# A change to a kernel

A Trainium2 kernel in raw Bass. Each change is traced through the code before it is run; then its result is given, and at the end why.

## The inputs

From the reference program:

~~~python
kernel_name = 'mk_seq_postln_d4_jaxref_r8_9b6edc'
~~~

The reference program's inputs, by name, type and shape:

~~~text
L0_attn_hidden_states: float32 [2, 512, 512]
L0_attn_w_qkv: float32 [768, 512]
L0_attn_b_qkv: float32 [768]
L0_attn_w_dense: float32 [512, 512]
L0_attn_b_dense: float32 [512]
L0_ffn_Wq: float32 [64, 512]
L0_ffn_Wr: float32 [48, 64]
L0_ffn_aux_keys: float32 [128, 64]
L0_ffn_aux_values: float32 [128, 512]
L0_ffn_Wvd: float32 [32, 512]
L0_ffn_Wvu: float32 [512, 32]
L0_ffn_Wu1: float32 [128, 512]
L0_ffn_bu1: float32 [128]
L0_ffn_Wu2: float32 [1, 128]
L0_ffn_bu2: float32 [1]
L0_ffn_gate_w1: float32 []
L0_ffn_gate_bias: float32 []
L0_ffn_log_rel: float32 [128]
L1_attn_Wq: float32 [4096, 512]
L1_attn_Wk: float32 [1024, 512]
L1_attn_Wv: float32 [1024, 512]
L1_attn_Wo: float32 [512, 4096]
L1_ffn_Wg: float32 [1376, 512]
L1_ffn_Wu: float32 [1376, 512]
L1_ffn_Wd: float32 [512, 1376]
L1_ffn_ag: float32 [1376]
L1_ffn_au: float32 [1376]
L1_ffn_ad: float32 [512]
L2_attn_Wq: float32 [512, 512]
L2_attn_bq: float32 [512]
L2_attn_Wk: float32 [512, 512]
L2_attn_bk: float32 [512]
L2_attn_Wv: float32 [512, 512]
L2_attn_bv: float32 [512]
L2_attn_Wo: float32 [512, 512]
L2_attn_bo: float32 [512]
L2_ffn_gate_w: float32 [8, 512]
L2_ffn_base_w: float32 [512, 512]
L2_ffn_base_b: float32 [512]
L2_ffn_lora_A: float32 [8, 16, 512]
L2_ffn_lora_B: float32 [8, 512, 16]
L3_attn_wq: float32 [512, 512]
L3_attn_wk: float32 [512, 128]
L3_attn_wv: float32 [512, 128]
L3_attn_wo: float32 [512, 512]
L3_ffn_w1q: float32 [1376, 128]
L3_ffn_a1: float32 [2, 512]
L3_ffn_b1: float32 [1376, 2]
L3_ffn_w3q: float32 [1376, 128]
L3_ffn_a3: float32 [2, 512]
L3_ffn_b3: float32 [1376, 2]
L3_ffn_w2q: float32 [512, 344]
L3_ffn_a2: float32 [2, 1376]
L3_ffn_b2: float32 [512, 2]
~~~

## The kernel

This version passes the check below. Parts that the changes do not touch are left out, as marked.

~~~python
from contextlib import ExitStack
import numpy as np
import concourse.bass as bass
from concourse import mybir
F32 = mybir.dt.float32
BF16 = mybir.dt.bfloat16
F32R = mybir.dt.float32r
U32 = mybir.dt.uint32
ALU = mybir.AluOpType
ACT = mybir.ActivationFunctionType
AX = mybir.AxisListType
P = 128
NB = 2
T = 512
NT = T // P
D = 512
NC = D // P
# ... lines 18 to 29 left out
M3 = 12
class Signal:
    batch = 0
    def __init__(self, sem, name, per=0):
        self.sem, self.name, self.per, self.total = sem, name, per, 0
    def at(self, n):
        return Signal.batch * self.per + n
# ... lines 37 to 42 left out
        self.both = both
    def __getitem__(self, key):
        return self.both[(key[0], Signal.batch) + key[1:]]
class Share:
    def __init__(self, whole, before):
        self.whole, self.sem, self.before = whole, whole.sem, before
    def at(self, n):
        return self.before + n
class Steps:
    def __init__(self, eng, sig):
        self.eng, self.sig, self.n = eng, sig, 0
    def done(self, ins):
        self.n += 1
        ins.then_inc(self.sig.sem, 1)
        return self.n
    def wait(self, n=None):
        self.eng.wait_ge(self.sig.sem, self.n if n is None else n)
    def link(self, ins):
        self.done(ins)
        self.wait()
def build(nc, d, out):
    ctx = ExitStack()
    sigs = {}
    def sig(name, per=0):
        sigs[name] = Signal(ctx.enter_context(nc.semaphore(name)), name, per)
        return sigs[name]
    def sb(name, shape, dt=F32, where=None):
        return (where or ctx).enter_context(nc.sbuf_tensor(name, shape, dt))
    with ctx:
        PS = ctx.enter_context(nc.psum_tensor("PS", [P, 8, 512], F32))
        XBB = sb("XBB", [P, NB, NT, D])
        XTT = sb("XTT", [P, NB, NC, T])
        XB, XT = PerBatch(XBB), PerBatch(XTT)
# ... lines 76 to 83 left out
        S = sb("S", [P, 2, D])
# ... lines 85 to 93 left out
        WB = sb("WB", [P, 5120])
        XLs = ExitStack()
# ... lines 96 to 98 left out
        XLs.close()
        WC = sb("WC", [P, 4640])
        S_const = sig("const_loaded")
        S_w0, S_w0o, S_w2, S_w3 = sig("w0_loaded"), sig("w0o_loaded"), sig("w2_loaded"), sig("w3_loaded")
        S_f0, S_b2, S_f2, S_f3 = sig("f0_w_loaded"), sig("b2_loaded"), sig("f2_w_loaded"), sig("f3_w_loaded")
        S_x = [sig("x%d_loaded" % b) for b in range(NB)]
        S_xT = [sig("xT%d_loaded" % b) for b in range(NB)]
        S_bar = sig("stage_done")
        S_store = sig("x_stored")
        S_step = sig("vector_step")
# ... lines 109 to 114 left out
        start = sig("constants_ready")
# ... lines 116 to 123 left out
            def gpsimd(self, pool):
                pass
        TAIL = "y_ready var_ready rstd_ready x_ready xt_psum_ready xt_ready".split()
        s_tail = {k: sig("tail_" + k) for k in TAIL}
        class Tail(Stage):
            def __init__(self, b, y_tile=None, y_done=None, mul=None, add=None, times=1.0,
# ... lines 130 to 132 left out
                self.XB, self.XT = XBB[:, b], XTT[:, b]
                self.y, self.y_done, self.mul, self.add_t, self.last = y_tile, y_done, mul, add, last
# ... lines 135 to 139 left out
                self.s_y, self.s_v, self.s_r, self.s_x, self.s_tp, self.s_t = [
# ... lines 141 to 150 left out
            def tensor(self, pe):
                for t in range(NT + 2):
                    if t < NT and self.y:
                        if t >= 2 and not self.banks:
                            pe.wait_ge(self.s_v.sem, self.s_v.at(t - 1))
                        self.y(pe, t, PS[:, self.y_bank(t), :]).then_inc(self.s_y.sem, 1)
# ... lines 157 to 165 left out
            def mean(self, dve, st, t, y):
                src = S[:, t % 2, :]
                self.slot_free(dve, t)
                if y is not None:
                    if self.y:
                        dve.wait_ge(self.s_y.sem, self.s_y.at(t + 1))
# ... lines 172 to 175 left out
                    if self.mul is not None:
                        st.link(dve.tensor_tensor(src, y, self.mul, ALU.mult))
                        y = src
                    st.link(dve.scalar_tensor_tensor(src, self.XB[:, t, :], self.times, y, ALU.mult, ALU.add))
                    if self.add_t is not None:
                        st.link(dve.tensor_tensor(src, src, self.add_t, ALU.add))
                else:
                    src = self.XB[:, t, :]
                st.link(dve.bn_stats(stat[:, t % 2, :], src))
                st.link(dve.bn_aggr(mv[:, t % 2, :], stat[:, t % 2, :]))
                dve.tensor_scalar(ve[:, t % 2, :], mv[:, t % 2, 1:2], EPS, None, ALU.add)\
                   .then_inc(self.s_v.sem, 1)
            def finish(self, dve, u):
                dve.wait_ge(self.s_r.sem, self.s_r.at(u + 1))
                src = S[:, u % 2, :] if self.y or self.y_done else self.XB[:, u, :]
                dve.tensor_scalar(self.XB[:, u, :], src, mv[:, u % 2, 0:1], rstd[:, u % 2, :],
                                  ALU.subtract, ALU.mult).then_inc(self.s_x.sem, 1)
# ... lines 193 to 200 left out
            def root(self, pool, t):
                pool.wait_ge(self.s_v.sem, self.s_v.at(t + 1))
                self.slot_free(pool, t)
                pool.tensor_tensor(rstd[:, t % 2, :], ve[:, t % 2, :], halfneg[:, :], ALU.pow)\
                    .then_inc(self.s_r.sem, 1)
            def gpsimd(self, pool):
                for t in range(NT):
                    self.root(pool, t)
            def take(self, act, t, ps):
                act.wait_ge(self.s_tp.sem, self.s_tp.at(t + 1))
                act.copy(self.XT[:, :, t * P:(t + 1) * P], ps.rearrange("p (c q) -> p c q", c=NC))\
# ... lines 212 to 215 left out
        L1 = ExitStack()
# ... lines 217 to 227 left out
        VH = sb("VH", [P, 3, P], F32R, L1)
        VL = sb("VL", [P, 3, P], F32R, L1)
        qF = sb("qF", [P, 3, P], F32, L1)
        qH = sb("qH", [P, 3, 384], F32R, L1)
        qL = sb("qL", [P, 3, 384], F32R, L1)
        RA = sb("RA", [P, 3, T], F32, L1)
        RB = sb("RB", [P, 2, T], F32, L1)
        PR = sb("PR", [P, 2, SCOLS], F32, L1)
        PTF = sb("PTF", [P, P], F32, L1)
        PTH = sb("PTH", [P, 10, P], F32R, L1)
        PTL = sb("PTL", [P, 10, P], F32R, L1)
        OTH = sb("OTH", [P, GQ, T], F32R, L1)
        OTL = sb("OTL", [P, GQ, T], F32R, L1)
        NX = sb("NX", [P, 2, NT], F32, L1)
        SM = sb("SM", [P, 2, NT], F32, L1)
        RCP = sb("RCP", [P, 2, NT], F32, L1)
# ... lines 244 to 249 stand in the diff
            for t in range(NT):
                st.done(dve.bn_stats(VST[:, NT * b + t, :], XBB[:, b, t, :]))
            st.wait()
            for t in range(NT):
                dve.bn_aggr(VV[:, NT * b + t, :], VST[:, NT * b + t, :]).then_inc(s_lv.sem, 1)
        A16 = ExitStack()
        KQ = sb("KQ", [P, 48, T], BF16, A16)
        PB = sb("PB", [P, PBS, T], F32, A16)
        CTX = sb("CTX", [P, 2, NT, P], F32, A16)
        OT = sb("OT", [P, T], F32, A16)
        HI = sb("HI", [P, 3, T], BF16, A16)
        MID = sb("MID", [P, 3, T], BF16, A16)
        LOW = sb("LOW", [P, 3, T], BF16, A16)
        REST = sb("REST", [P, 2, T], F32, A16)
        NM = sb("NM", [P, 2, 16], F32, A16)
# ... lines 265 to 268 left out
        A16.close()
# ... lines 270 to 275 left out
        s16 = {k: sig("a16_" + k) for k in (
# ... lines 277 to 279 left out
            "ctxT_psum ctxT_ready biased").split()}
        class Attention16(Stage):
            def __init__(self, W, Wo, nkv, scale, loaded, cols=None, vbias=None, rope=False, bo=None,
# ... lines 283 to 285 left out
                self.cols, self.vbias, self.rope, self.bo = cols, vbias, rope, bo
# ... lines 287 to 314 left out
            def rows(self, m):
                share = self.on["rows%d_loaded" % (m % 3)]
# ... lines 317 to 326 left out
            def bias(self, m, p=slice(0, P)):
                b, kind, i = self.chunks[m]
                n = i if kind == "q" else 4 + i
                return self.cols[p, n:n + 1]
            def bank(self, m):
                return self.banks[m] if m < self.each else AUX
            def project(self, pe, m, c):
                on = self.on
                b, kind, i = self.chunks[m]
                at = P * i + (D if kind == "k" else 0)
# ... lines 337 to 348 left out
                x = pe.matmul(PS[:, self.bank(m), :], self.W[:, c, at:at + P], XTT[:, b, c, :],
# ... lines 350 to 354 left out
            def project_v(self, pe, b, t, c):
                on, n = self.on, self.nkv * HD
                at = D + n
# ... lines 358 to 361 left out
                x = pe.matmul(ps, XTT[:, b, c, t * P:(t + 1) * P], self.W[:, c, at:at + n],
# ... lines 363 to 367 left out
            def scores(self, pe, G, a):
# ... lines 369 to 376 left out
                if a == 0 and G % 2 == 0:
                    k, q = self.row_chunks(G)
                    pe.wait_ge(*self.rows(k))
                    pe.wait_ge(*self.rows(q))
# ... lines 381 to 384 left out
                for j, h in enumerate(range(first, last)):
# ... lines 386 to 424 left out
            def pv(self, pe, G, part):
                on, b = self.on, G // GROUPS
                if part == 0 and G == 0:
# ... lines 428 to 430 left out
                elif part == 0:
# ... lines 432 to 434 left out
                if part == 0 and G % GROUPS == 0:
                    pe.wait_ge(on["v_ready"].sem, on["v_ready"].at((b + 1) * (NT if self.wide else 1)))
                pe.wait_ge(on["probs_ready"].sem, on["probs_ready"].at(10 * G + (4, 8, 10)[part]))
                for j in ((0,), (1, 3), (2,))[part]:
# ... lines 439 to 457 left out
            def out_part(self, pe, b, t, c, bank):
                on = self.on
                pe.wait_ge(on["ctxT_ready"].sem, on["ctxT_ready"].at(NC * b + c + 1))
                return pe.matmul(PS[:, bank, :], XTT[:, b, c, t * P:(t + 1) * P], self.Wo[:, c, :],
# ... lines 462 to 464 left out
            def aside(self, pe, s, k):
# ... lines 466 to 478 left out
                if 0 <= t < NT and k >= 7:
# ... lines 480 to 483 left out
                    if k == 9:
                        x.then_inc(self.tails[0].s_y.sem, 1)
                        self.aux = self.tails[0].s_v.sem, self.tails[0].s_v.at(t + 1)
# ... lines 487 to 490 left out
            def tensor(self, pe):
# ... lines 492 to 519 left out
                for s in range(last):
                    more = s + 2 < last
                    for k in range(10):
                        self.scoresT(pe, s, k)
                        self.aside(pe, s, k)
                        if more and k in (0, 1, 2, 5, 6, 7):
                            self.scores(pe, s + 2, (0, 1, 2, 5, 6, 7).index(k))
# ... lines 527 to 534 left out
                        if not more and k in (1, 4, 6, 9):
                            t = (1, 4, 6, 9).index(k)
# ... lines 537 to 541 left out
                for part in range(3):
                    self.pv(pe, last - 1, part)
# ... lines 544 to 554 left out
            def take(self, dve, m):
# ... lines 556 to 561 left out
                if self.rope:
                    x = dve.tensor_tensor(REST[:, m % 2, :], ROT[:, m % 2, :], HI[:, m % 3, :], ALU.subtract)
                elif self.cols is None:
                    x = dve.tensor_tensor(REST[:, m % 2, :], ps, HI[:, m % 3, :], ALU.subtract)
                else:
                    x = dve.scalar_tensor_tensor(REST[:, m % 2, :], ps, self.bias(m), HI[:, m % 3, :],
                                                 ALU.add, ALU.subtract)
                x.then_inc(s16["rest_ready"].sem, 1)
            def turn(self, dve, m):
# ... lines 571 to 574 left out
                lo, hi = slice(0, 64), slice(64, P)
                dve.scalar_tensor_tensor(ROT_A[:, m % 2, :], ps, self.bias(m), rope_cos, ALU.add, ALU.mult)
                dve.scalar_tensor_tensor(ROT_B[lo, m % 2, :], ps[hi], self.bias(m, hi), rope_sin[hi],
                                         ALU.add, ALU.mult)
                dve.scalar_tensor_tensor(ROT_B[hi, m % 2, :], ps[lo], self.bias(m, lo), rope_sin[lo],
                                         ALU.add, ALU.mult).then_inc(s16["turned"].sem, 1)
# ... lines 581 to 696 left out
            def low(self, pool, m):
                on = self.on
                pool.wait_ge(on["mid_ready"].sem, on["mid_ready"].at(m + 1))
                pool.tensor_tensor(LOW[:, m % 3, :], REST[:, m % 2, :], MID[:, m % 3, :], ALU.subtract)\
                    .then_inc(s16["lo_ready"].sem, 1)
            def split_max(self, pool, G):
# ... lines 703 to 709 left out
                pool.tensor_tensor(NMR[:, :], nm, n3[:, 0, :], ALU.subtract).then_inc(s16["max_step"].sem, 1)
# ... lines 711 to 772 left out
            def high(self, act, m):
                on = self.on
                if self.rope:
                    act.wait_ge(on["rotated"].sem, on["rotated"].at(m + 1))
                else:
                    act.wait_ge(on["proj_psum"].sem, on["proj_psum"].at(m + 1))
                if m >= 3:
                    act.wait_ge(*self.rows(m - 3))
                if self.rope:
                    x = act.copy(HI[:, m % 3, :], ROT[:, m % 2, :])
                elif self.cols is None:
                    x = act.copy(HI[:, m % 3, :], PS[:, self.bank(m), :])
                else:
                    x = act.activation(HI[:, m % 3, :], PS[:, self.bank(m), :], ACT.Identity, bias=self.bias(m))
                x.then_inc(s16["hi_ready"].sem, 1)
            def middle(self, act, m):
                on = self.on
                act.wait_ge(on["rest_ready"].sem, on["rest_ready"].at(m + 1))
                act.copy(MID[:, m % 3, :], REST[:, m % 2, :]).then_inc(s16["mid_ready"].sem, 1)
# ... lines 792 to 807 left out
            def take_ctx(self, act, C, bank):
# ... lines 809 to 814 left out
                act.copy(XTT[:, b, c, :], PS[:, bank, :]).then_inc(s16["ctxT_ready"].sem, 1)
            def take_out(self, act, G):
                on = self.on
                act.wait_ge(on["pv_ready"].sem, on["pv_ready"].at(3 * G + 3))
                act.copy(OT[:, :], PS[:, 7, :]).then_inc(s16["outT_ready"].sem, 1)
# ... lines 820 to 882 left out
            def load_rows(self, sp, m):
# ... lines 884 to 893 left out
                rows = s16["rows%d_loaded" % (m % 3)]
                sp.wait_ge(on["mid_ready"].sem, on["mid_ready"].at(m + 1))
                for r in (4, 5) if kind == "q" else (1, 5):
                    sp.dma_start(KQ[r:SR:6, a:a + 8, :], MID[:, m % 3, :]).then_inc(rows.sem, 16)
                sp.wait_ge(on["lo_ready"].sem, on["lo_ready"].at(m + 1))
                r = 3 if kind == "q" else 0
                sp.dma_start(KQ[r:SR:6, a:a + 8, :], LOW[:, m % 3, :]).then_inc(rows.sem, 16)
            def high_rows(self, eng, m):
# ... lines 902 to 905 left out
                rows = s16["rows%d_loaded" % (m % 3)]
                eng.wait_ge(on["hi_ready"].sem, on["hi_ready"].at(m + 1))
                for r in (0, 1, 2) if kind == "q" else (2, 3, 4):
                    eng.dma_start(KQ[r:SR:6, a:a + 8, :], HI[:, m % 3, :]).then_inc(rows.sem, 16)
# ... lines 910 to 961 left out
        class Ffn0(Stage):
# ... lines 963 to 974 left out
            def tensor(self, pe):
# ... lines 976 to 1009 left out
                for n in range(NB * NT + 2):
                    if n < NB * NT:
# ... lines 1012 to 1014 left out
                        if t >= 2:
                            pe.wait_ge(self.tails[b].s_v.sem, self.tails[b].s_v.at(t - 1))
                        self.y_tile(pe, b, t).then_inc(self.tails[b].s_y.sem, 1)
# ... lines 1018 to 1033 left out
            def scalar(self, act):
# ... lines 1035 to 1051 left out
                for b in range(NB):
                    act.wait_ge(f0["wT_psum"].sem, b + 1)
                    act.copy(W0T[:, b, :], PS[:, 3, :]).then_inc(f0["wT_ready"].sem, 1)
# ... lines 1055 to 1060 left out
            def gpsimd(self, pool):
                a1.low(pool, 0, "a")
                self.tails[0].gpsimd(pool)
                for t in range(NT):
                    self.tails[1].root(pool, t)
                    if t == 2:
                        a1.x_low(pool, 0, (0,))
                a1.x_low(pool, 0, (1, 2, 3))
# ... lines 1069 to 1149 left out
        class Attention1(Stage):
# ... lines 1151 to 1183 left out
            def scores(self, pe, n, i):
# ... lines 1185 to 1192 left out
                if i < 3:
                    rows, keys = slice((2 - i) * P, (3 - i) * P), slice(0, w)
# ... lines 1195 to 1301 left out
            def rope_low(self, pool, p):
                x, hi, lo = self.high_part(p)
                pool.wait_ge(s1["rope_hi"].sem, p + 1)
                pool.tensor_tensor(lo, x, hi.bitcast(F32), ALU.subtract).then_inc(s1["rope"].sem, 1)
# ... lines 1306 to 1309 left out
            def low_pT(self, dve, n, i):
# ... lines 1311 to 1314 left out
                dve.tensor_tensor(PTL[:, at, :], PS[:, 4 + i % 2, 0:m * P].rearrange("p (j q) -> p j q", q=P),
                                  PTH[:, at, :].bitcast(F32), ALU.subtract).then_inc(s1["pT"].sem, 1)
# ... lines 1317 to 1333 left out
            def add(self, dve, u):
                for t in range(NT):
                    dve.wait_ge(s1["y"].sem, 4 * u + t + 1)
                    x = XBB[:, u % NB, t, :]
                    dve.tensor_tensor(x, PS[:, 6 + t % 2, :], x, ALU.add).then_inc(s1["added"].sem, 1)
# ... lines 1339 to 1393 left out
            def copy_pT(self, act, n, i):
# ... lines 1395 to 1400 left out
                act.copy(PTH[:, t:t + 3 * m - 2:3, :], ps[:, 0:m, :]).then_inc(s1["pT_hi"].sem, 1)
            def high_o(self, act, n):
# ... lines 1403 to 1405 left out
                act.copy(OTH[:, n % GQ, :], PS[:, 6, :]).then_inc(s1["oT_hi"].sem, 1)
            def rope_high(self, act, p):
                x, hi, _ = self.high_part(p)
                act.wait_ge(s1["sum"].sem, p + 1)
                act.copy(hi, x).then_inc(s1["rope_hi"].sem, 1)
            def high(self, act, g, which):
                if which == "a":
                    act.wait_ge(s1["a_loaded"].sem, 16 * (g + 1))
                    if g:
                        act.wait_ge(s1["proj"].sem, 5 * (NB * g - 1) + 2)
                    act.copy(A1H[:, :, :], A1[:, :, 0:256]).then_inc(s1["a_hi"].sem, 1)
                elif which == "b":
                    act.wait_ge(s1["b_loaded"].sem, 16 * (g + 1))
                    if g:
                        act.wait_ge(s1["proj"].sem, 5 * NB * g)
                    act.copy(B1H[:, :, :], B1).then_inc(s1["b_hi"].sem, 1)
                else:
                    act.wait_ge(s1["wo_loaded"].sem, 16 * (g + 1))
                    if g:
                        act.wait_ge(s1["y"].sem, 4 * NB * g)
                    act.copy(Wo1H[:, :, :], Wo1).then_inc(s1["wo_hi"].sem, 1)
            def x_high(self, act, b):
                for c in range(NC):
                    act.copy(XH[b][:, c, :], XTT[:, b, c, :]).then_inc(s1_xh.sem, 1)
# ... lines 1430 to 1478 left out
            def sum(self, pool, p):
# ... lines 1480 to 1495 left out
                pool.tensor_tensor(a[:, upper], a[:, upper], b[:, upper], ALU.add).then_inc(s1["sum"].sem, 1)
            def low(self, pool, g, which):
                if which == "a":
                    pool.wait_ge(s1["a_hi"].sem, g + 1)
                    pool.tensor_tensor(A1L[:, :, :], A1[:, :, 0:256], A1H[:, :, :].bitcast(F32), ALU.subtract)\
                        .then_inc(s1["a_lo"].sem, 1)
                elif which == "b":
                    pool.wait_ge(s1["b_hi"].sem, g + 1)
                    pool.tensor_tensor(B1L[:, :, :], B1, B1H[:, :, :].bitcast(F32), ALU.subtract)\
                        .then_inc(s1["b_lo"].sem, 1)
                else:
                    pool.wait_ge(s1["wo_hi"].sem, g + 1)
                    pool.tensor_tensor(Wo1L[:, :, :], Wo1, Wo1H[:, :, :].bitcast(F32), ALU.subtract)\
                        .then_inc(s1["wo_lo"].sem, 1)
            def gpsimd(self, pool):
                self.low(pool, 0, "b")
                for p in range(3):
                    self.sum(pool, p)
                    self.rope_low(pool, p)
                self.x_low(pool, 1)
                for n in range(GQ * NU):
                    u, h = divmod(n, GQ)
                    if self.parts(n):
                        self.low(pool, *self.parts(n))
                    for i in range(NT):
                        pool.wait_ge(s1["recip"].sem, 4 * n + i + 1)
                        pr = PR[:, n % 2, OFF[NT - 1 - i]:OFF[NT - 1 - i] + (NT - i) * P]
                        pool.tensor_scalar(pr, pr, RCP[:, n % 2, i:i + 1], 1.0, ALU.mult, ALU.mult)\
                            .then_inc(s1["norm"].sem, 1)
                        if n and i == 1:
                            for p in self.ready(n - 1):
                                self.rope_low(pool, p)
                    ahead = 5 * u + (3, 4, 6, 7)[h]
                    if ahead < 5 * NU:
                        self.sum(pool, ahead)
                    if h == 1 and u + 1 < NU:
                        self.sum(pool, 5 * u + 5)
                    if n >= GQ * NU - 2:
                        for t in range(2):
                            self.tails[0].root(pool, 2 * (n - (GQ * NU - 2)) + t)
                f1s[0].low(pool, 0)
                f1s[0].begin_gpsimd(pool)
                self.tails[1].gpsimd(pool)
# ... lines 1539 to 1560 left out
        F1 = ExitStack()
# ... lines 1562 to 1570 left out
        F1.close()
        H1 = WB[:, 3072:4096].rearrange("p (s n) -> p s n", s=2)
        AD = WB[:, 4096:4608]
        f1 = {k: sig("f1_" + k) for k in (
            "scales_loaded w0 w1 w2 w3 x_hi x_lo w_hi w_lo gu_psum silu h h_hi h_lo down").split()}
# ... lines 1576 to 1582 left out
        def gated(pe, m, gate, up):
            for b, pairs in ((m % 2, gate), (2 + m % 2, up)):
                for i, (w, x) in enumerate(pairs):
                    ins = pe.matmul(PS[:, b, :], w, x, start=(i == 0), stop=(i == len(pairs) - 1))
            return ins
        M = NB * M1
        class Ffn1(Stage):
# ... lines 1590 to 1593 left out
            def gate_up(self, pe, m):
                b = m // M1
                high, low = WHs[m], WLs[m]
                if m >= 2:
                    pe.wait_ge(f1["h"].sem, m - 1)
                pe.wait_ge(f1["w_hi"].sem, m + 1)
                for kind, (w, x) in enumerate(((high, XH2), (high, XL2), (low, XH2))):
                    if kind == 2:
                        pe.wait_ge(f1["w_lo"].sem, m + 1)
# ... lines 1603 to 1610 left out
                ins.then_inc(f1["gu_psum"].sem, 1)
            def down(self, pe, m):
                high, low = WHs[m][:, 1024:1536], WLs[m][:, 1024:1536]
                pe.wait_ge(f1["h_lo"].sem, m + 1)
                for t in range(NT):
                    if m == M1:
                        pe.wait_ge(self.tails[0].s_t.sem, self.tails[0].s_t.at(t + 1))
                    rows = slice(t * P, (t + 1) * P)
                    for i, (h, w) in enumerate(((HH, high), (HL, high), (HH, low))):
                        x = pe.matmul(PS[:, 4 + t, :], h[:, m % 2, rows], w,
# ... lines 1621 to 1644 left out
            def high(self, act, m):
                act.wait_ge(f1["w%d" % (m % RING)].sem, 16 * (m // RING + 1))
                if m > RING:
                    act.wait_ge(f1["down"].sem, m - RING + 1)
                act.copy(WHs[m], f1w[m % RING]).then_inc(f1["w_hi"].sem, 1)
            def scalar(self, act):
                self.high(act, 1)
                act.wait_ge(f1["scales_loaded"].sem, 32)
                for m in range(M):
                    act.wait_ge(f1["gu_psum"].sem, m + 1)
                    if m >= 2:
                        act.wait_ge(f1["h"].sem, m - 1)
                    act.activation(SG[:, m % 2, :], PS[:, m % 2, :], ACT.Silu, scale=AGU[:, 0, m % M1:m % M1 + 1])\
                       .then_inc(f1["silu"].sem, 1)
# ... lines 1659 to 1664 left out
                    act.copy(HH[:, m % 2, :], H1[:, m % 2, :]).then_inc(f1["h_hi"].sem, 1)
                    if m + 2 < M:
                        self.high(act, m + 2)
# ... lines 1668 to 1672 left out
            def begin_scalar(self, act):
                for c in range(NC):
                    act.copy(XH2[0][c], XTT[:, 0, c, :]).then_inc(f1["x_hi"].sem, 1)
            def begin_gpsimd(self, pool):
                for c in range(NC):
                    pool.wait_ge(f1["x_hi"].sem, c + 1)
                    pool.tensor_tensor(XL2[0][c], XTT[:, 0, c, :], XH2[0][c].bitcast(F32), ALU.subtract)\
                        .then_inc(f1["x_lo"].sem, 1)
            def split_x(self, dve, b, c):
                dve.tensor_copy(XH2[b][c], XTT[:, b, c, :]).then_inc(f1["x_hi"].sem, 1)
                dve.wait_ge(f1["x_hi"].sem, NC * b + c + 1)
                dve.tensor_tensor(XL2[b][c], XTT[:, b, c, :], XH2[b][c].bitcast(F32), ALU.subtract)\
                   .then_inc(f1["x_lo"].sem, 1)
            def hidden(self, dve, m):
                dve.wait_ge(f1["silu"].sem, m + 1)
# ... lines 1688 to 1690 left out
                dve.tensor_tensor(HL[:, m % 2, :], H1[:, m % 2, :], HH[:, m % 2, :].bitcast(F32),
                                  ALU.subtract).then_inc(f1["h_lo"].sem, 1)
# ... lines 1693 to 1710 left out
            def gpsimd(self, pool):
                for m in range(1, M):
                    self.low(pool, m)
                    if m in (M1 + 2, M1 + 3):
                        for t in range(2):
                            self.tails[0].root(pool, 2 * (m - M1 - 2) + t)
                self.tails[1].gpsimd(pool)
            def low(self, pool, m):
                pool.wait_ge(f1["w_hi"].sem, m + 1)
                pool.tensor_tensor(WLs[m], f1w[m % RING], WHs[m].bitcast(F32), ALU.subtract)\
                    .then_inc(f1["w_lo"].sem, 1)
            def load(self, sp, m):
                sp.dma_start(f1w[m % RING], d["f1_w"][m % M1]).then_inc(f1["w%d" % (m % RING)].sem, 16)
            def sync(self, sp):
# ... lines 1725 to 1730 left out
                for m in range(RING, M):
                    sp.wait_ge(f1["w_lo"].sem, m - RING + 1)
                    self.load(sp, m)
                    if m in (15, 16, 17, 18):
                        at = slice((m - 15) * 2048, (m - 14) * 2048)
                        sp.wait_ge(f1["gu_psum"].sem, M1)
                        sp.dma_start(WA[:, at], d["w2"][:, at]).then_inc(S_w2.sem, 16)
        F2 = ExitStack()
# ... lines 1739 to 1746 left out
        F2.close()
        f2 = {k: sig("f2_" + k, n) for k, n in dict(
# ... lines 1749 to 1753 left out
        class Ffn2(Stage):
            b = 0
            def __init__(self):
                one = Tail(0, self.low_part, add=f2_b)
                self.tails = [one, Tail(1, self.low_part, add=f2_b, after=one)]
            def base_part(self, pe, b, t):
                for c in range(NC):
                    pe.matmul(PS[:, t, :], XTT[:, b, c, t * P:(t + 1) * P], f2_base[:, c, :], start=(c == 0), stop=False)
            def low_part(self, pe, b, t):
                return pe.matmul(PS[:, t, :], LT[:, b, t * P:(t + 1) * P], f2_B, start=False, stop=True)
            def low(self):
                return PS[:, 4:8, :].rearrange("p a (s n) -> p (a s) n", s=2)
            def x_bank(self, t):
                return PS[:, 5 + 2 * (t % 2), :]
            def tensor(self, pe):
                pe.wait_ge(S_f2.sem, 16)
                for b in range(NB):
                    for t in range(NT):
                        for c in range(NC):
                            x = pe.matmul(self.low()[:, NT * b + t, 0:136], XTT[:, b, c, t * P:(t + 1) * P],
# ... lines 1774 to 1784 left out
                for t in range(NT):
                    self.low_part(pe, 0, t).then_inc(one.s_y.sem, 1)
                pe.wait_ge(f2["lT_ready"].sem, 2)
                for t in range(NT):
                    pe.wait_ge(one.s_v.sem, one.s_v.at(t + 1))
                    self.base_part(pe, 1, t)
                    self.low_part(pe, 1, t).then_inc(two.s_y.sem, 1)
# ... lines 1792 to 1802 left out
            def scalar(self, act):
                act.wait_ge(f2["diff"].sem, 1)
                act.activation(GW[:, 1, :], GW[:, 0, :], ACT.Exp).then_inc(f2["exp"].sem, 1)
                for b in range(NB):
                    act.wait_ge(f2["lT_psum"].sem, b + 1)
                    act.copy(LT[:, b, :], PS[:, 4 + 2 * b, :]).then_inc(f2["lT_ready"].sem, 1)
                for tail in self.tails:
                    for t in range(NT):
                        tail.take(act, t, self.x_bank(t))
            def gpsimd(self, pool):
                for tail in self.tails:
                    tail.gpsimd(pool)
            def vector(self, dve, st):
# ... lines 1816 to 1818 left out
                st.link(dve.tensor_copy(LG[:, :, :], self.low()[:, :, P:P + 8]))
                for n in range(N):
                    st.done(dve.max(M82[:, n, :], LG[:, n, :]))
                st.wait()
                dve.tensor_tensor(GW[:, 0, :], M82[:, :, 1], M82[:, :, 0], ALU.subtract)\
                   .then_inc(f2["diff"].sem, 1)
                for n in range(N):
                    st.done(dve.max_index(I8[:, n, :], M82[:, n, :], LG[:, n, :]))
                st.wait()
                st.link(dve.tensor_copy(IF[:, :, :], I8[:, :, 0:2]))
                bc = lambda a: a.unsqueeze(2).to_broadcast([P, N, 8])
                for k in range(2):
                    st.done(dve.tensor_tensor(WF[:, k, :, :], iota8[:, :].unsqueeze(1).to_broadcast([P, N, 8]),
                                              bc(IF[:, :, k]), ALU.is_equal))
                dve.wait_ge(f2["exp"].sem, 1)
                st.link(dve.tensor_scalar(GW[:, 2, :], GW[:, 1, :], 1.0, None, ALU.add))
                st.link(dve.reciprocal(GW[:, 2, :], GW[:, 2, :]))
                st.link(dve.tensor_scalar(GW[:, 2, :], GW[:, 2, :], 2.0, None, ALU.mult))
                st.link(dve.tensor_tensor(GW[:, 3, :], GW[:, 2, :], GW[:, 1, :], ALU.mult))
                for k in range(2):
                    st.done(dve.tensor_tensor(WF[:, k, :, :], WF[:, k, :, :], bc(GW[:, 2 + k, :]), ALU.mult))
                st.wait()
                st.link(dve.tensor_tensor(WF[:, 0, :, :], WF[:, 0, :, :], WF[:, 1, :, :], ALU.add))
                for b in range(NB):
                    rows = slice(b * NT, (b + 1) * NT)
                    dve.tensor_tensor(LO[:, b].rearrange("p t (e r) -> p t e r", e=8),
                                      self.low()[:, rows, 0:P].rearrange("p t (e r) -> p t e r", e=8),
                                      WF[:, 0, rows, :].unsqueeze(3).to_broadcast([P, NT, 8, 16]), ALU.mult)\
                       .then_inc(f2["low_ready"].sem, 1)
                for n in range(N + 1):
                    if n < N:
                        self.tails[n // NT].mean(dve, st, n % NT, PS[:, n % NT, :])
                    if n:
# ... lines 1852 to 1858 stand in the diff
        BP = sb("BP", [LR, 2 * M3 * P], F32R, F3)
# ... lines 1860 to 1870 stand in the diff
        f3_w2 = WB[:, 3072:4608].rearrange("p (k n) -> p k n", k=3)
        f3_a13 = WB[:, 4608:4992].rearrange("p (c n) -> p c n", c=NC)
        f3_b = WA[0:LR, 5120:8192]
        class Ffn3(Stage):
            b = 0
            def __init__(self):
                one = Tail(0, self.y_tile, last=True)
# ... lines 1878 to 1901 stand in the diff
                else:
                    pe.wait_ge(f3["z2"].sem, 1)
                for m in range(M3):
                    pe.wait_ge(f3["h"].sem, M3 * b + m + 1)
                    j = 32 * (m % 4)
                    x = pe.matmul(PS[j:j + 32, 6, :], A2[:, m, :], H3[:, m, :], start=(m < 4), stop=(m >= M3 - 4),
                                  tile_position=(0, j))
                x.then_inc(f3["z2_psum"].sem, 1)
            def tensor(self, pe):
                pe.wait_ge(S_f3.sem, 80)
                for b in range(NB):
                    for c in range(NC):
                        x = pe.matmul(PS[0:LR, 7 - 2 * b, :], f3_a13[:, c, :], XTT[:, b, c, :],
                                      start=(c == 0), stop=(c == NC - 1))
# ... lines 1916 to 1922 stand in the diff
                        if b and m in (1, 3, 5, 7):
                            self.y_tile(pe, 0, m // 2)
                    self.two_columns(pe, b)
                for t in range(NT):
# ... lines 1927 to 1935 stand in the diff
                        act.wait_ge(f3["gu_psum"].sem, n + 1)
# ... lines 1937 to 1971 stand in the diff
                        n = M3 * b + m
                        dve.wait_ge(f3["silu"].sem, n + 1)
                        if n == M3:
                            dve.wait_ge(f3["z2_psum"].sem, 1)
                        dve.tensor_tensor(H3[:, m, :], PS[:, 2 + m % 2, :], SG3[:, m % 2, :], ALU.mult)\
# ... lines 1977 to 1988 stand in the diff
                    if t:
                        self.tails[1].finish(dve, t - 1)
# ... lines 1991 to 2001 stand in the diff
                        sp.wait_ge(tail.s_x.sem, tail.s_x.at(t + 1))
                        sp.dma_start(out[b, :, t, :], XBB[:, b, t, :]).then_inc(S_store.sem, 16)
        consts += [(iota8[:, :], d["c_iota8"]), (bcols[:, :], d["c_bcols"]), (WB[:, 0:1024], d["c_rope0"])]
        W0 = WA[:, 0:3072].rearrange("p (c n) -> p c n", c=NC)
        Wo0 = WA[:, 3072:5120].rearrange("p (c n) -> p c n", c=NC)
        b0v = WA[:, 5120:5248]
        bo0 = WA[:, 5248:5760]
        W2 = WA[:, 0:6144].rearrange("p (c n) -> p c n", c=NC)
        Wo2 = WA[:, 6144:8192].rearrange("p (c n) -> p c n", c=NC)
        b2v = WC[:, 3616:4128]
        bo2 = WC[:, 4128:4640]
        W3 = WA[:, 0:3072].rearrange("p (c n) -> p c n", c=NC)
        Wo3 = WA[:, 3072:5120].rearrange("p (c n) -> p c n", c=NC)
        def load0(eng):
            eng.wait_ge(S_w0.sem, 16)
# ... lines 2017 to 2030 left out
        def prefetch2(sp, k):
# ... lines 2032 to 2035 left out
            else:
                at = slice((0, 2048, 4096)[k - 1], (2048, 4096, 5120)[k - 1])
                sp.dma_start(WA[:, at], d["w3"][:, at]).then_inc(S_w3.sem, 16)
        def prefetch3(sp, k):
            at = slice(1248 * k, 1248 * (k + 1))
            sp.dma_start(WB[:, at], d["f3_w"][:, at]).then_inc(S_f3.sem, 16)
            if k == 3:
                sp.dma_start(f3_b, d["f3_b"]).then_inc(S_f3.sem, 16)
# ... lines 2044 to 2054 left out
        def _(pe):
            pe.wait_ge(start.sem, START)
            pe.wait_ge(S_const.sem, 16 * len(consts))
            for k, stage in enumerate(stages):
# ... lines 2059 to 2063 left out
        def _(act):
            act.wait_ge(start.sem, START)
            for k, stage in enumerate(stages):
# ... lines 2067 to 2071 left out
        def _(dve):
# ... lines 2073 to 2078 left out
            for k, stage in enumerate(stages):
# ... lines 2080 to 2084 left out
        def _(pool):
            pool.wait_ge(start.sem, START)
            for k, stage in enumerate(stages):
# ... lines 2088 to 2092 left out
        def _(sp):
            def until(stage):
                sp.wait_ge(S_bar.sem, 4 * (stages.index(stage) + 1))
            sp.dma_start(XTT[:, 0], d["xT"][0]).then_inc(S_xT[0].sem, 16)
# ... lines 2097 to 2102 left out
            sp.dma_start(XTT[:, 1], d["xT"][1]).then_inc(S_xT[1].sem, 16)
# ... lines 2104 to 2131 left out
def tables():
# ... lines 2133 to 2143 left out
    rows = lambda a, b: np.repeat(np.concatenate([a, b], 1).T, 8, axis=0)
    c["c_rope0"] = np.concatenate([rows(cos, cos), rows(sin, -sin)], 1).astype(f)
# ... lines 2146 to 2155 left out
    both = np.concatenate([cos, cos], 0)
# ... lines 2157 to 2160 left out
def layout(i):
# ... lines 2162 to 2164 left out
    a["x"] = np.ascontiguousarray(x.reshape(NB, NT, P, D).transpose(0, 2, 1, 3))
# ... lines 2166 to 2189 left out
    a["f0_w"] = np.concatenate([
# ... lines 2191 to 2195 left out
        bc(i["L0_ffn_gate_w1"]), bc(i["L0_ffn_gate_bias"])], 1).astype(f, copy=False)
    q = i["L1_attn_Wq"].reshape(L1KV, GQ * L1D, D)
    k = i["L1_attn_Wk"].reshape(L1KV, L1D, D)
    v = i["L1_attn_Wv"].reshape(L1KV, L1D, D)
# ... lines 2200 to 2202 left out
    w = i["L1_attn_Wo"].T.reshape(L1KV, GQ, L1D, D)
    a["w1o"] = np.ascontiguousarray(w.transpose(0, 2, 1, 3)).reshape(L1KV, P, -1)
    pad = M1 * P - 1376
    def rows(w):
        return np.concatenate([w, np.zeros((pad,) + w.shape[1:], f)])
    gu = [rows(i[n]).reshape(M1, P, NC, P).transpose(0, 3, 2, 1).reshape(M1, P, 512)
          for n in ("L1_ffn_Wg", "L1_ffn_Wu")]
    dn = rows(np.ascontiguousarray(i["L1_ffn_Wd"].T)).reshape(M1, P, D)
    a["f1_w"] = np.ascontiguousarray(np.concatenate(gu + [dn], 2))
    a["f1_agu"] = np.ascontiguousarray(np.stack([rows(i["L1_ffn_ag"]).reshape(M1, P).T,
                                                 rows(i["L1_ffn_au"]).reshape(M1, P).T], 1))
# ... lines 2214 to 2217 left out
    ga = np.concatenate([i["L2_ffn_lora_A"].reshape(P, D), i["L2_ffn_gate_w"]]).T
    a["f2_w"] = np.concatenate([
        chunked(i["L2_ffn_base_w"].T).reshape(P, -1), chunked(ga).reshape(P, -1),
        i["L2_ffn_lora_B"].transpose(0, 2, 1).reshape(P, D), bc(i["L2_ffn_base_b"])], 1)
# ... lines 2222 to 2242 left out
    b2 = np.zeros((4, 32, D), f)
    b2[:, 0:2] = i["L3_ffn_b2"].T
    a["f3_b2"] = b2.reshape(P, D)
    return {k: np.ascontiguousarray(v) for k, v in a.items()}
def kernel(**inputs):
# ... lines 2248 to 2253 left out
    out = nc.dram_tensor("out", (NB, P, NT, D), F32, kind="ExternalOutput").ap()
# ... lines 2255 to 2257 left out
    return np.ascontiguousarray(y.transpose(0, 2, 1, 3)).reshape(NB, T, D)
~~~

## The check

Each version is built for the chip and then run in the instruction-level simulator with its race detector on. The run must end, and the outputs must be finite and agree with the reference within bounds. A version can fail by a data race, a semaphore race, a deadlock, NaN or inf, wrong values, a read of memory that it has not written, or a refusal by the build. The simulator fills memory that was never written with NaN and refuses most reads of bytes that still belong to an earlier tile. The race detector takes semaphore waits and drains, with what follows from them, as order. Queue order serves between TensorE's matmuls and transposes, except in the row-tile case below; on another engine it does not order a compute instruction's write after an earlier compute instruction's read, whatever the distance. It also counts as data races, when nothing orders them, two engines on one PSUM bank and 32-partition quadrant, reads included; two matmuls from different row tiles of one tiling mode into one bank and quadrant; and two Pool instructions in which different Q7 cores both read or both write the same 16 partitions, the cores being counted from each operand's start partition. A wait on an engine's compute instruction covers its earlier compute instructions. Most reads of SBUF or PSUM bytes last written under another tensor's name are refused, padding included.

## Change 1, to the kernel above

~~~diff
--- before.py
+++ after.py
@@ -244,6 +244,12 @@
         Wo1H = sb("Wo1H", [P, GQ, D], F32R, L1)
         Wo1L = sb("Wo1L", [P, GQ, D], F32R, L1)
         L1.close()
+        WAs = ExitStack()
+        W2H = sb("W2H", [P, 3, D], F32R, WAs)
+        W2L = sb("W2L", [P, 3, D], F32R, WAs)
+        XSH = sb("XSH", [P, NB, T], F32R, WAs)
+        XSL = sb("XSL", [P, NB, T], F32R, WAs)
+        WAs.close()
         WA = sb("WA", [P, 8192])
         s_lv, s_lvd = sig("variance_ready"), sig("logvar_ready")
         def variances(dve, st, b):
@@ -1852,7 +1858,7 @@
                         self.tails[(n - 1) // NT].finish(dve, (n - 1) % NT)
                 dve.wait_ge(self.tails[1].s_x.sem, self.tails[1].s_x.at(NT))
         F3 = ExitStack()
-        XS = sb("XS", [P, NB, T], F32, F3)
+        XS = sb("XS", [P, T], F32, F3)
         XS2 = sb("XS2", [P, T], F32, F3)
         LR = 96
         Z = sb("Z", [LR, NB, T], F32R, F3)
@@ -1860,11 +1866,15 @@
         Z2 = sb("Z2", [P, T], F32, F3)
         H3 = sb("H3", [P, M3, T], F32, F3)
         HS = sb("HS", [P, 3, T], F32, F3)
+        HSH = sb("HSH", [P, 3, T], F32R, F3)
+        HSL = sb("HSL", [P, 3, T], F32R, F3)
+        W13H = sb("W13H", [P, 3, 2, D], F32R, F3)
+        W13L = sb("W13L", [P, 3, 2, D], F32R, F3)
         SG3 = sb("SG3", [P, 2, T], F32, F3)
         B2 = sb("B2", [P, D], F32, F3)
         A2 = sb("A2", [P, M3, 32], F32, F3)
         F3.close()
-        f3 = {k: sig("f3_" + k) for k in "xs z_psum z_hi z gu_psum silu h z2_psum z2 hs".split()}
+        f3 = {k: sig("f3_" + k) for k in "xs xs_hi xs_lo z_psum z_hi z gu_psum silu h z2_psum z2 part hs hs_hi hs_lo w_hi w_lo".split()}
         f3_b_hi, f3_b_lo = sig("f3_b_hi"), sig("f3_b_lo")
         f3_a2_loaded = sig("f3_a2_loaded")
         f3_w1, f3_w3 = WB[:, 0:1536], WB[:, 1536:3072]
@@ -1878,24 +1888,32 @@
                 self.tails = [one, Tail(1, self.y_tile, last=True, after=one)]
             def y_tile(self, pe, b, t):
                 tail = self.tails[b]
+                if t >= 2:
+                    pe.wait_ge(tail.s_v.sem, tail.s_v.at(t - 1))
+                rows = slice(t * P, (t + 1) * P)
+                for k in range(3):
+                    if t == 0:
+                        if b == 0 and k == 0:
+                            pe.wait_ge(f3["w_lo"].sem, 4)
+                        pe.wait_ge(f3["hs_lo"].sem, 3 * b + k + 1)
+                    for i, (h, w) in enumerate(((HSH, W2H), (HSH, W2L), (HSL, W2H))):
+                        pe.matmul(PS[:, 4 + t % 2, :], h[:, k, rows], w[:, k, :], start=(k == 0 and i == 0), stop=False)
                 if t == 0:
                     pe.wait_ge(f3["z2"].sem, b + 1)
-                    pe.wait_ge(f3["hs"].sem, 3 * (b + 1))
-                if t >= 2:
-                    pe.wait_ge(tail.s_v.sem, tail.s_v.at(t - 1))
-                for k in range(3):
-                    pe.matmul(PS[:, 4 + t % 2, :], HS[:, k, t * P:(t + 1) * P], f3_w2[:, k, :], start=(k == 0), stop=False)
                 pe.matmul(PS[:, 4 + t % 2, :], Z2[:, t * P:(t + 1) * P], B2[:, :], start=False, stop=True)\
                   .then_inc(tail.s_y.sem, 1)
             def gate_up(self, pe, b, m):
                 n = M3 * b + m
                 if n >= 2:
                     pe.wait_ge(f3["h"].sem, n - 1)
-                cols = slice(m * P, (m + 1) * P)
-                gated(pe, m, [(f3_w1[:, cols], XS[:, b, :]), (BP[:, cols], Z[:, b, :])],
-                      [(f3_w3[:, cols], XS[:, b, :]),
-                       (BP[:, M3 * P + m * P:M3 * P + (m + 1) * P], Z[:, b, :])])\
-                    .then_inc(f3["gu_psum"].sem, 1)
+                if b == 0 and m % 4 == 0:
+                    pe.wait_ge(f3["w_lo"].sem, m // 4 + 1)
+                def three(i):
+                    cols = slice(m % 4 * P, (m % 4 + 1) * P)
+                    hi, lo = W13H[:, m // 4, i, cols], W13L[:, m // 4, i, cols]
+                    return [(hi, XSH[:, b, :]), (lo, XSH[:, b, :]), (hi, XSL[:, b, :]),
+                            (BP[:, (i * M3 + m) * P:(i * M3 + m + 1) * P], Z[:, b, :])]
+                gated(pe, m, three(0), three(1)).then_inc(f3["gu_psum"].sem, 1)
             def two_columns(self, pe, b):
                 if b == 0:
                     pe.wait_ge(f3_a2_loaded.sem, 32)
@@ -1916,7 +1934,7 @@
                     x.then_inc(f3["z_psum"].sem, 1)
                 pe.wait_ge(f3_b_lo.sem, 2)
                 for b in range(NB):
-                    pe.wait_ge(f3["xs"].sem, b + 1)
+                    pe.wait_ge(f3["xs_lo"].sem, b + 1)
                     pe.wait_ge(f3["z"].sem, b + 1)
                     for m in range(M3):
                         self.gate_up(pe, b, m)
@@ -1927,9 +1945,15 @@
                     self.y_tile(pe, 1, t)
             def scalar(self, act):
                 act.wait_ge(S_f3.sem, 80)
+                self.high(act, 0)
                 for k in range(2):
                     act.copy(BP[:, k * M3 * P:(k + 1) * M3 * P], f3_b[:, k * M3 * P:(k + 1) * M3 * P])\
                        .then_inc(f3_b_hi.sem, 1)
+                    if k == 0:
+                        self.high_x(act, 0)
+                for m in (4, 8):
+                    self.high(act, m)
+                act.copy(W2H[:, :, :], f3_w2).then_inc(f3["w_hi"].sem, 1)
                 for b in range(NB):
                     for m in range(M3):
                         n = M3 * b + m
@@ -1937,35 +1961,74 @@
                         if n >= 2:
                             act.wait_ge(f3["h"].sem, n - 1)
                         act.activation(SG3[:, m % 2, :], PS[:, m % 2, :], ACT.Silu).then_inc(f3["silu"].sem, 1)
+                        if n == 3:
+                            self.high_x(act, 1)
+                    for k in range(3):
+                        act.wait_ge(f3["hs"].sem, 3 * b + k + 1)
+                        if b and k == 0:
+                            act.wait_ge(self.tails[0].s_y.sem, self.tails[0].s_y.at(NT))
+                        act.copy(HSH[:, k, :], HS[:, k, :]).then_inc(f3["hs_hi"].sem, 1)
                     act.wait_ge(f3["z2_psum"].sem, b + 1)
                     if b:
                         act.wait_ge(self.tails[0].s_y.sem, self.tails[0].s_y.at(NT))
                     act.mul(Z2[:, :], PS[:, 6, :], 0.5).then_inc(f3["z2"].sem, 1)
+            def high(self, act, m):
+                for i, w in enumerate((f3_w1, f3_w3)):
+                    act.copy(W13H[:, m // 4, i, :], w[:, m * P:(m + 4) * P]).then_inc(f3["w_hi"].sem, 1)
+            def low(self, pool, m):
+                for i, w in enumerate((f3_w1, f3_w3)):
+                    pool.wait_ge(f3["w_hi"].sem, m // 2 + i + 1)
+                    x = pool.tensor_tensor(W13L[:, m // 4, i, :], w[:, m * P:(m + 4) * P],
+                                           W13H[:, m // 4, i, :].bitcast(F32), ALU.subtract)
+                x.then_inc(f3["w_lo"].sem, 1)
+            def high_x(self, act, b):
+                act.wait_ge(f3["xs"].sem, b + 1)
+                act.copy(XSH[:, b, :], XS[:, :]).then_inc(f3["xs_hi"].sem, 1)
+            def low_x(self, dve, b):
+                dve.wait_ge(f3["xs_hi"].sem, b + 1)
+                dve.tensor_tensor(XSL[:, b, :], XS[:, :], XSH[:, b, :].bitcast(F32), ALU.subtract)\
+                   .then_inc(f3["xs_lo"].sem, 1)
             def narrow(self, dve, st, b):
-                st.done(dve.tensor_tensor(XS[:, b, :], XTT[:, b, 0, :], XTT[:, b, 1, :], ALU.add))
+                if b:
+                    dve.wait_ge(f3["xs_lo"].sem, b)
+                st.done(dve.tensor_tensor(XS[:, :], XTT[:, b, 0, :], XTT[:, b, 1, :], ALU.add))
                 st.link(dve.tensor_tensor(XS2[:, :], XTT[:, b, 2, :], XTT[:, b, 3, :], ALU.add))
-                dve.tensor_tensor(XS[:, b, :], XS[:, b, :], XS2[:, :], ALU.add).then_inc(f3["xs"].sem, 1)
+                dve.tensor_tensor(XS[:, :], XS[:, :], XS2[:, :], ALU.add).then_inc(f3["xs"].sem, 1)
+            def narrow_z(self, dve, b):
                 dve.wait_ge(f3["z_psum"].sem, b + 1)
                 dve.tensor_scalar(Z[:, b, :], PS[0:LR, 7 - 2 * b, :], 0.5, None, ALU.mult).then_inc(f3["z_hi"].sem, 1)
                 dve.wait_ge(f3["z_hi"].sem, b + 1)
                 low = slice(32, 64)
                 dve.scalar_tensor_tensor(Z[low, b, :], PS[low, 7 - 2 * b, :], 0.5, Z[low, b, :].bitcast(F32),
                                          ALU.mult, ALU.subtract).then_inc(f3["z"].sem, 1)
-            def sums(self, dve, st, b):
-                dve.wait_ge(f3["h"].sem, M3 * (b + 1))
-                if b:
-                    dve.wait_ge(self.tails[0].s_y.sem, self.tails[0].s_y.at(NT))
-                for k in range(3):
-                    st.link(dve.tensor_tensor(HS[:, k, :], H3[:, k, :], H3[:, 3 + k, :], ALU.add))
-                    st.link(dve.tensor_tensor(HS[:, k, :], HS[:, k, :], H3[:, 6 + k, :], ALU.add))
-                    dve.tensor_tensor(HS[:, k, :], HS[:, k, :], H3[:, 9 + k, :], ALU.add)\
-                       .then_inc(f3["hs"].sem, 1)
+            def part(self, pool, b, m):
+                pool.wait_ge(f3["h"].sem, M3 * b + m + 1)
+                k = m % 3
+                if m < 6:
+                    if b:
+                        pool.wait_ge(f3["hs_lo"].sem, k + 1)
+                    x = pool.tensor_tensor(HS[:, k, :], H3[:, k, :], H3[:, m, :], ALU.add)
+                else:
+                    pool.wait_ge(f3["part"].sem, 6 * b + m - 5)
+                    x = pool.tensor_tensor(HS[:, k, :], HS[:, k, :], H3[:, m, :], ALU.add)
+                x.then_inc(f3["part"].sem, 1)
+            def whole(self, dve, b, k):
+                dve.wait_ge(f3["part"].sem, 6 * b + 4 + k)
+                dve.wait_ge(f3["h"].sem, M3 * b + 10 + k)
+                dve.tensor_tensor(HS[:, k, :], HS[:, k, :], H3[:, 9 + k, :], ALU.add).then_inc(f3["hs"].sem, 1)
+            def low_h(self, dve, b, k):
+                dve.wait_ge(f3["hs_hi"].sem, 3 * b + k + 1)
+                dve.tensor_tensor(HSL[:, k, :], HS[:, k, :], HSH[:, k, :].bitcast(F32), ALU.subtract)\
+                   .then_inc(f3["hs_lo"].sem, 1)
             def vector(self, dve, st):
+                dve.wait_ge(S_f3.sem, 80)
                 self.narrow(dve, st, 0)
                 low = slice(64, 96)
                 dve.wait_ge(f3_b_hi.sem, 1)
                 dve.tensor_tensor(BP[low, 0:M3 * P], f3_b[low, 0:M3 * P],
                                   BP[low, 0:M3 * P].bitcast(F32), ALU.subtract).then_inc(f3_b_lo.sem, 1)
+                self.low_x(dve, 0)
+                self.narrow_z(dve, 0)
                 one = self.tails[0]
                 for b in range(NB):
                     for m in range(M3):
@@ -1977,12 +2040,18 @@
                            .then_inc(f3["h"].sem, 1)
                         if n == 2:
                             self.narrow(dve, st, 1)
+                        if n == 4:
+                            self.low_x(dve, 1)
+                            self.narrow_z(dve, 1)
+                        if m >= 9:
+                            self.whole(dve, b, m - 9)
                         if b and m in (2, 4, 6, 8):
                             t = m // 2 - 1
                             one.mean(dve, st, t, PS[:, 4 + t % 2, :])
                         if b and m in (4, 6, 8, 10):
                             one.finish(dve, m // 2 - 2)
-                    self.sums(dve, st, b)
+                    for k in range(3):
+                        self.low_h(dve, b, k)
                 for t in range(NT + 1):
                     if t < NT:
                         self.tails[1].mean(dve, st, t, PS[:, 4 + t % 2, :])
@@ -1991,11 +2060,23 @@
                 dve.wait_ge(self.tails[1].s_x.sem, self.tails[1].s_x.at(NT))
             def gpsimd(self, pool):
                 low, up = slice(64, 96), slice(M3 * P, 2 * M3 * P)
+                self.low(pool, 0)
+                pool.wait_ge(f3["w_lo"].sem, 1)
                 pool.wait_ge(f3_b_hi.sem, 2)
                 pool.tensor_tensor(BP[low, up], f3_b[low, up], BP[low, up].bitcast(F32), ALU.subtract)\
                     .then_inc(f3_b_lo.sem, 1)
-                for tail in self.tails:
-                    tail.gpsimd(pool)
+                pool.wait_ge(f3_b_lo.sem, 2)
+                for m in (4, 8):
+                    self.low(pool, m)
+                pool.wait_ge(f3["w_hi"].sem, 7)
+                pool.tensor_tensor(W2L[:, :, :], f3_w2, W2H[:, :, :].bitcast(F32), ALU.subtract)\
+                    .then_inc(f3["w_lo"].sem, 1)
+                for b in range(NB):
+                    for m in range(3, 9):
+                        self.part(pool, b, m)
+                        if b and m in (3, 5, 7, 8):
+                            self.tails[0].root(pool, (3, 5, 7, 8).index(m))
+                self.tails[1].gpsimd(pool)
             def store(self, sp):
                 for b, tail in enumerate(self.tails):
                     for t in range(NT):
~~~

### Trace

1. The diff in order.
 - `W2H`, `W2L`, `XSH`, `XSL` (F32R) are placed on the bytes of `WA`.
 - `XS` loses its batch axis. `HSH`, `HSL`, `W13H`, `W13L` join F3, along with seven semaphores.
 - `y_tile` takes three F32R products per k from `HSH/HSL/W2H/W2L`. `gate_up` uses `W13H/W13L` and `XSH/XSL`; `tensor` waits `xs_lo`.
 - `scalar` gains the high splits. Helpers `high`, `low`, `high_x`, `low_x` are new, and `narrow` is divided.
 - `sums` becomes Pool `part`, DVE `whole` and `low_h`.
 - `vector` and `gpsimd` are rescheduled, with tail 0's roots inside the part loop.

2. Does the overlay touch live bytes of `WA`? `W2H` and `W2L` are 3*512*4 = 6144 B each, `XSH` and `XSL` 4096 B each, so 20480 B = 5120 floats. `f3_b = WA[0:LR, 5120:8192]` starts exactly there and stays under its own name. Columns 0:5120 held `W3` and `Wo3`, belonging to the stage before. The stage-entry lines are left out; `S_bar` and `until` show a count of 4 per stage. Each new name is written before its reads: `W2H`/`XSH` by ACT, `W2L` by Pool, `XSL` by DVE.

3. F3 space. Old total: 4096+2048+4096+12288+2048+24576+6144+4096+2048+1536 = 62976 B. New: minus 2048, plus 2*6144 and 2*12288, giving 97792 B. Other tensors in left-out lines prevent a full sum. For comparison, WA+F3 is 130560 B over the base that L1 also uses, and L1's printed tensors with 1280-column `PR` reach about 78 KB before its left-out splits. No overflow is shown.

4. Weight counters. ACT increments `w_hi` twice each for m = 0, 4, 8 and once for `W2H`: 7. Pool waits `m // 2 + i + 1`: 1,2, then 3,4, then 5,6, then 7. `w_lo` rises once per `low` call, on the second subtract, so 3, then 4 with `W2L`. PE waits 1, 2, 3 at m = 0, 4, 8 and 4 in `y_tile`. The slices are [P,512] into [P,512]. All counts agree.

5. Do Pool's partition-64 operands clash with full-width ones on other Q7 cores? `BP[low, up]` starts at 64, whereas `low` starts at 0. `pool.wait_ge(f3["w_lo"].sem, 1)` precedes the BP subtract, and `pool.wait_ge(f3_b_lo.sem, 2)` follows it. That second count needs both DVE's and Pool's increments, so neither alone can meet it. Closed by these two waits.

6. Startup cycle? ACT: high(0), BP half 0, high_x(0) waiting xs 1, BP half 1, the rest. DVE: narrow(0) gives xs 1, waits f3_b_hi 1 (already ahead of high_x on ACT), then low_x(0) on xs_hi 1, then narrow_z(0) on z_psum, which PE emits without DVE. Nothing loops back.

7. Single `XS`: can narrow(1) overwrite it while it is being read? DVE waits `xs_lo` 1, which follows its own read, and that read followed `xs_hi` 1, ACT's read. `XS2`'s earlier read is covered through xs, then xs_hi. At n = 2 narrow(1) gives xs 2; ACT copies after n = 3; DVE low_x(1) at n = 4 waits xs_hi 2. DVE at n = 3 needs silu 4, issued before ACT's copy. narrow_z(1) reads bank 5; PE takes bank 5 for y only in b = 1, after `z` 2. No gap remains.

8. Part counts. After part(b,m), `part` is 6b+m-2. m = 6 waits 6b+1, which is m = 3's, same k; m = 8 waits 6b+3. whole(b,k) waits 6b+4+k, part m = 6+k, and h M3*b+10+k, which is H3[9+k]. Does b = 1 overwrite H3 while Pool reads it? whole(0,2) at n = 11 waits part 6, before n = 12; PE's reads are covered by z2_psum 1; DVE's own reads of H3[9+k] complete before low_h passes `hs_hi`. Part(1,3..5) rewrites HS[k] after hs_lo k+1, which follows DVE's read and, through hs_hi, ACT's read.

9. `sums` carried an s_y wait for b = 1. The PE reads now concern HSH and HSL. ACT waits `s_y.at(NT)` before copying k = 0 of b = 1, and low_h(1,k) waits hs_hi 3+k+1, after it. Z2 keeps its own wait. The protection has moved with the buffers.

10. Bank 4 at y_tile(1,0), which has no s_v wait: does it overtake mean(2) of tail 0? The first matmul waits hs_lo 4, from low_h(1,0), issued on DVE after mean(3) at m = 8; a wait on it covers earlier DVE instructions. In y_tile(0,2), s_v 1 covers bank 4. Start is set only at k = 0, i = 0. The Trainium skill's PSUM page says a first matmul clears its bank's bits on the 32-partition quadrants it writes; gate, y and z2 use banks 0-3, 4-5 and 6, and z2's four open groups in bank 6 write different quadrants, so no open group clears another's bits.

11. Deadlock in b = 1. root(0) follows part(1,3), needing h 16 and s_v 1 (mean 0 at m = 2); finish(0) is at m = 4. root(1) follows part 5; finish(1) at m = 6. root(2) follows part 7 and needs mean 2 from m = 6; finish(2) at m = 8. root(3) follows part 8 and mean 3 at m = 8; finish(3) at m = 10. whole(1,0) at m = 9 needs part(1,6), behind root(1) only; whole(1,2) needs part 8, behind root(2), whose s_v 3 came at m = 6. ACT reaches the hs waits only after its twelve silus, while whole needs no later ACT work. low_h(0) then frees part(1). Every edge points back in time.

12. Operand legality. Matmul pairs are F32R with F32R; Z2 with B2 stays F32, a separate instruction in the same group, as gate_up formerly mixed them. Pool touches only SBUF. DVE's two-input subtracts start in one quadrant. hi·hi + hi·lo + lo·hi drops only lo·lo, so values should hold.

13. Weighing. No unordered pair, cycle or miscount was found. The riskiest access is the overwrite of H3 and HS between batches, closed by whole(0,2)'s `part` wait and the `hs_lo` wait in `part`. Residual doubt lies in the space total and unseen stage entry. The forecast is a pass.

Verdict before the run: it passes the check (chance of passing: 82 in 100).

### Result

The version passed the check. It also gave the right result on a Trainium2 chip.

## Why change 1 passed

A near version failed with a data race:

~~~text
RaceCondition: Serialization hazard (Pool instruction with Q7 core 4 reading SBUF partitions 64-79 then Pool instruction with Q7 core 0 reading SBUF partitions 64-79): the earlier instruction is Pool instruction #1357 and engine Pool is only synchronized with Pool instructions through #1355 when the current instruction issues; two Q7 cores both reading, or both writing, the same 16 SBUF partitions at the same time can corrupt data and hang the Pool engine (seen on trn2 hardware). Make the Pool engine wait for the earlier instruction's completion before it issues the current one.
Earlier instruction:
[cut]
~~~

From that version to this one:

~~~diff
--- before.py
+++ after.py
@@ -2062,7 +2062,9 @@
                 low, up = slice(64, 96), slice(M3 * P, 2 * M3 * P)
                 self.low(pool, 0)
+                pool.wait_ge(f3["w_lo"].sem, 1)
                 pool.wait_ge(f3_b_hi.sem, 2)
                 pool.tensor_tensor(BP[low, up], f3_b[low, up], BP[low, up].bitcast(F32), ALU.subtract)\
                     .then_inc(f3_b_lo.sem, 1)
+                pool.wait_ge(f3_b_lo.sem, 2)
                 for m in (4, 8):
                     self.low(pool, m)
~~~

The place most easily broken is Pool's short subtract on `low, up = slice(64, 96), ...`, which sits between full-width Pool subtracts in the new `gpsimd`. By the check, Q7 cores are counted from each operand's start partition: in the start-0 operands of `self.low(pool, 0)` partitions 64-79 belong to core 4, and in `BP[low, up]` they belong to core 0.

In the near version only `pool.wait_ge(f3_b_hi.sem, 2)` stands between them. It waits on ACT, so it does not cover Pool's own subtract. The message says core 4 then core 0, both reading 64-79, with Pool synchronised through #1355 while the earlier instruction is #1357. The full-width instruction therefore comes first: it is one of the two subtracts of `low(pool, 0)`, and the later instruction is the `BP` subtract. Which of the two subtracts it is, the cut listing does not show.

`pool.wait_ge(f3["w_lo"].sem, 1)` closes it: `w_lo` rises on the last of these two subtracts, and a wait covers earlier Pool instructions. `pool.wait_ge(f3_b_lo.sem, 2)` guards the reverse order, core 0 then core 4 in `low(pool, 4)`. The count of 2 needs both DVE's and Pool's increments. That reverse case without its wait is not run.

The rule comes from the check and the message; the message says the hazard was seen on trn2 hardware.

The trace in hindsight. Step 5 decided it: it asked about the partition-64 operands beside full-width ones and closed both directions with the two waits that the near version lacks.

Step 11 is false at "behind root(1) only": Pool's order is part(1,3), root(0), part(1,4), part(1,5), root(1), part(1,6), so root(0) is ahead too. root(0) needs `s_v` 1, from the mean at m = 2, so no cycle follows.

Steps 2 and 3 rested on left-out stage entry and other tensors. The pass settles that the kernel fits and that no refused read of the overlaid `WA` bytes occurs. Step 11 also leans on the left-out `slot_free`; the run ended, so no deadlock arose. The chip gave the right result as well.

To carry over. When a change puts Pool instructions whose operands start at another partition next to full-width ones, count the Q7 cores from each operand's start and look for a wait on Pool's own completion both before and after; a wait on another engine's semaphore need not cover it.
